# A change to a kernel

A Trainium2 kernel in raw Bass. Each change is traced through the code before it is run; then its result is given, and at the end why.

## The inputs

From the reference program:

~~~python
kernel_name = 'mk_gnn_ffn_d2_gnn_r8_e4cc66'
~~~

The reference program's inputs, by name, type and shape:

~~~text
x: float32 [6250, 256]
src: int32 [200000]
dst: int32 [200000]
L0_gnn_W1: float32 [256, 512]
L0_gnn_b1: float32 [512]
L0_gnn_W2: float32 [512, 256]
L0_gnn_b2: float32 [256]
L0_ffn_Wr: float32 [256, 8]
L0_ffn_br: float32 [8]
L0_ffn_W1: float32 [8, 256, 256]
L0_ffn_b1: float32 [8, 256]
L0_ffn_g1: float32 [8, 256]
L0_ffn_be1: float32 [8, 256]
L0_ffn_m1: float32 [8, 256]
L0_ffn_v1: float32 [8, 256]
L0_ffn_W2: float32 [8, 256, 256]
L0_ffn_b2: float32 [8, 256]
L0_ffn_g2: float32 [8, 256]
L0_ffn_be2: float32 [8, 256]
L0_ffn_m2: float32 [8, 256]
L0_ffn_v2: float32 [8, 256]
L0_ffn_Wo: float32 [8, 256, 256]
L0_ffn_bo: float32 [8, 256]
L1_gnn_W_fc: float32 [4, 256, 64]
L1_gnn_W_al: float32 [4, 64, 1]
L1_gnn_W_ar: float32 [4, 64, 1]
L1_gnn_W_res: float32 [4, 256, 64]
L1_ffn_Wr: float32 [256, 8]
L1_ffn_br: float32 [8]
L1_ffn_W1: float32 [8, 256, 512]
L1_ffn_b1: float32 [8, 512]
L1_ffn_W2: float32 [8, 512, 256]
L1_ffn_b2: float32 [8, 256]
L1_ffn_gamma: float32 [256]
L1_ffn_beta: float32 [256]
~~~

## The kernel

This version passes the check below. Parts that the changes do not touch are left out, as marked.

~~~python
from contextlib import ExitStack
import concourse.bass as bass
from concourse import mybir
F32 = mybir.dt.float32
BF16 = mybir.dt.bfloat16
I32 = mybir.dt.int32
U32 = mybir.dt.uint32
ALU = mybir.AluOpType
ACT = mybir.ActivationFunctionType
AX = mybir.AxisListType
F32R = mybir.dt.float32r
P = 128
N = 6250
E = 200000
D = 256
KD = D // P
NB = -(-N // P)
LAST = N - (NB - 1) * P
NP = NB * P
G = 2
# ... lines 21 to 23 left out
SLOTS = 8
ROUNDS = -(-STEPS // SLOTS)
LOTS = SLOTS * G
ASLOTS = 16
# ... lines 28 to 37 left out
HEADS, DO = 4, 64
# ... lines 39 to 43 left out
SB = 7
NSB = NB // SB
TOK = SB * P
HALF = TOK // 2
X1, F1 = 8, 512
TOP = 2
# ... lines 50 to 53 left out
        self.sem, self.base, self.n, self.outer = sem, 0, 0, []
    def done(self, instruction, by=1):
        instruction.then_inc(self.sem, by)
        self.n += by
    def enter(self, i, per_round):
        self.outer.append((self.base, self.n, per_round))
        self.base, self.n = self.base + self.n + i * per_round, 0
    def leave(self, rounds):
        base, n, per_round = self.outer.pop()
        assert self.n == per_round, (self.sem, self.n, per_round)
        self.base, self.n = base, n + rounds * per_round
# ... lines 65 to 73 left out
    def sb(self, name, shape, dtype=F32):
        return self.ctx.enter_context(self.nc.sbuf_tensor(f"{self.stage}_{name}", shape, dtype))
    def ps(self, name, shape, dtype=F32):
        return self.ctx.enter_context(self.nc.psum_tensor(f"{self.stage}_{name}", shape, dtype))
    def sem(self, name):
        self.used.append(self.nc.alloc_semaphore(name=f"{self.stage}_{name}"))
        return self.used[-1]
    def sems(self, name, n):
        return [self.sem(f"{name}{i}") for i in range(n)]
# ... lines 83 to 86 left out
def spread(ap, shape):
    return ap.to_broadcast(shape)
# ... lines 89 to 119 left out
        part = s.sb("part", [P, TABLE, NB])
        block_of = s.sb("block_of", [P, TABLE])
        before = s.sb("before", [P, TABLE])
# ... lines 123 to 127 left out
        stats = s.sb("stats", [P, NB, 6])
        aggr = s.sb("aggr", [P, NB, 2])
        std = s.sb("std", [P, NB])
        rstd = s.sb("rstd", [P, NB])
        eps = s.sb("eps", [P, 1])
# ... lines 133 to 153 left out
        order = s.sem("order")
# ... lines 155 to 226 left out
            def _(act):
                act.wait_ge(stats_done, 1)
                act.activation(std[:, :], aggr[:, :, 1], ACT.Sqrt, bias=eps[:, 0:1]).then_inc(std_done, 1)
            @block.tensor
            def _(pe):
                pe.wait_ge(ends_compared, 1)
                pe.wait_ge(consts, 4)
                pe.matmul(row_ps[:, :], ends_before[:, :], keep.ones[0:ER, 0:1], start=True, stop=True).then_inc(row_found, 1)
                pe.wait_ge(start_ready, 1)
                pe.matmul(total[:, :], keep.ones[0:NB + 1, :], diagonal[:, :], start=True, stop=True).then_inc(summed, 1)
# ... lines 237 to 239 left out
                def then(instruction):
                    seq.done(instruction)
                    dve.wait_ge(order, seq.now)
# ... lines 243 to 314 left out
        cols = s.sb("cols", [P, SLOTS, G, 2], I32)
# ... lines 316 to 336 left out
        order = s.sem("order")
        turn = s.sem("turn")
        with nc.Block() as block:
            @block.sync
            def _(sp):
                regs = registers(sp, "scat_first", SLOTS)
                with sp.Fori(0, ROUNDS) as i:
                    firsts = step_values(sp, regs, keep.step_edge, i, E)
                    for u, first in enumerate(firsts):
                        sp.wait_ge(lists_free, i * SLOTS + u + 1)
                        sp.sem_inc(turn, 1)
                        sp.dma_start(cols[:, u, :, :].rearrange("p g t -> p (g t)"),
                                     keep.pair_list[bass.ds(first, STEP), :].rearrange("(p g) t -> p (g t)", g=G)
                                     ).then_inc(cols_in[u], 16)
                        sp.dma_start(rows[:, u, :], keep.src_list[bass.ds(first, STEP)].partition_broadcast(P)
                                     ).then_inc(rows_in[u], 16)
# ... lines 353 to 355 left out
                def then(instruction):
                    seq.done(instruction)
                    dve.wait_ge(order, seq.now)
# ... lines 359 to 471 left out
        eps = s.sb("eps", [P, 1])
# ... lines 473 to 493 left out
        order = s.sem("order")
# ... lines 495 to 542 left out
            def _(act):
                act.wait_ge(w1_turned, 1)
                for k in range(KD):
                    act.copy(w1t[:, :, k * P:(k + 1) * P], w1t_ps[k][:, :, :]).then_inc(w1t_ready, 1)
                act.wait_ge(var_ready, 1)
                act.wait_ge(norms_in, 160)
                act.activation(root[:, :, :], norms[:, :, 3, :], ACT.Sqrt, bias=eps[0:2 * X0, 0:1]).then_inc(root_ready, 1)
# ... lines 550 to 552 left out
                def then(instruction):
                    seq.done(instruction)
                    dve.wait_ge(order, seq.now)
# ... lines 556 to 598 left out
def turn_blocks(j):
    return range(2 * j, min(2 * j + 2, SB))
def mixture(nc, io, keep):
    with ExitStack() as ctx:
# ... lines 603 to 607 left out
        xt = s.sb("xt", [P, KD, TOK])
        xt_parts = [s.sb(f"xt_{n}", [P, KD, TOK]) for n in ("high", "low")]
        hidden = s.sb("hidden", [P, KD, TOK])
        h1_parts = [s.sb(f"h1_{n}", [P, KD, TOK]) for n in ("high", "low")]
        h2_parts = [s.sb(f"h2_{n}", [P, KD, TOK]) for n in ("high", "low")]
        weights = s.sb("weights", [P, 3, KD, D])
        weights_parts = [s.sb(f"weights_{n}", [P, 2, 3, KD, D]) for n in ("high", "low")]
        rows = s.sb("rows", [P, SB, GROW])
        residual = s.sb("residual", [P, SB, ROW])
        stats = [s.sb(f"stats{n}", [P, SB, 6]) for n in range(2)]
        aggr = [s.sb(f"aggr{n}", [P, SB, 2]) for n in range(2)]
        std = [s.sb(f"std{n}", [P, SB]) for n in range(2)]
        rstd = [s.sb(f"rstd{n}", [P, SB]) for n in range(2)]
        eps = s.sb("eps", [P, 1])
        logits = s.sb("logits", [P, SB, X0])
        gate = s.sb("gate", [P, SB, X0])
# ... lines 624 to 628 left out
        turn = [s.ps(f"turn{n}", [P, 512]) for n in range(2)]
        wide = [s.ps(f"wide{n}", [P, 512]) for n in range(4)]
        sums = [s.ps(f"sums{n}", [P, 512]) for n in range(2)]
        h_in = s.sem("h_in")
        parts_in = s.sem("parts_in")
        h_ready = s.sem("h_ready")
# ... lines 635 to 639 left out
        wide_full = s.sem("wide_full")
        sums_full = s.sem("sums_full")
        sums_free = s.sems("sums_free", 2)
        aggr_ready = s.sems("aggr_ready", 2)
# ... lines 644 to 652 left out
        xt_ready = s.sem("xt_ready")
        xt_high = s.sem("xt_high")
        xt_low = s.sem("xt_low")
# ... lines 656 to 663 left out
        order = s.sem("order")
        pause = s.sem("pause")
# ... lines 666 to 672 left out
        with nc.Block() as block:
# ... lines 674 to 734 left out
            def _(pool):
                low = lambda part, whole, high: pool.tensor_tensor(part.bitcast(F32R), whole, high, ALU.subtract)
                def split_weights(q, n, slot, nth):
                    pool.wait_ge(weights_high, nth + 1)
                    high, part = (weights_parts[m][:, slot, n, :, :] for m in range(2))
                    low(part, weights[:, n, :, :], high).then_inc(weights_low, 1)
                def split_h1(q):
                    for part in range(2):
                        for k in range(KD):
                            cols = slice(part * HALF, (part + 1) * HALF)
                            pool.wait_ge(h1_high, q * 4 + part * 2 + k + 1)
                            low(h1_parts[1][:, k, cols], hidden[:, k, cols], h1_parts[0][:, k, cols]).then_inc(h1_low, 1)
                def split_input(n):
                    for j in range(4):
                        cols = slice(2 * j * P, 2 * j * P + len(turn_blocks(j)) * P)
                        pool.wait_ge(xt_high, n * 4 + j + 1)
                        low(xt_parts[1][:, :, cols], xt[:, :, cols], xt_parts[0][:, :, cols]).then_inc(xt_low, 1)
                def add_parts(n, j, blocks, loads, done):
# ... lines 753 to 755 left out
                    for k in range(SUMS - 1):
                        here = bass.ds(j * 2, blocks)
# ... lines 758 to 804 left out
            def _(pe):
                pe.sem_inc(turn_full, 1)
                pe.sem_inc(sums_full, 1)
                def turn_over(half, c, tile, ready=None, first=0):
                    for j in range(4):
                        for b in turn_blocks(j):
                            if ready is not None:
                                pe.wait_ge(ready, first + b + 1)
                            if b == 2 * j:
                                pe.wait_ge(turn_free[(c + j) % 2], unused(half, c + j))
                            for k in range(KD):
                                at0 = (k * 2 + b - 2 * j) * P
                                last = pe.transpose(turn[(c + j) % 2][:, at0:at0 + P], tile[:, b, k * P:(k + 1) * P], keep.ident[:, :])
                        last.then_inc(turn_full, 1)
# ... lines 819 to 840 left out
                def product(out, left, right):
                    terms = [(l, r, k) for k in range(KD) for l, r in ((0, 0), (0, 1), (1, 0))]
                    for n, (l, r, k) in enumerate(terms):
                        last = pe.matmul(out, left(l, k).bitcast(F32R), right(r, k).bitcast(F32R),
                                         start=(n == 0), stop=(n == len(terms) - 1))
                    return last
# ... lines 847 to 916 left out
            def _(act):
                act.sem_inc(a1_taken, 1)
                act.sem_inc(h2_ready, 4)
                def copy_turns(half, c, tile, ready, before):
                    for j in range(4):
                        t = c + j
                        width = len(turn_blocks(j)) * P
                        act.wait_ge(turn_full, full(half, t))
                        act.copy(tile[:, :, 2 * j * P:2 * j * P + width],
                                 turn[t % 2][:, :].rearrange("p (k n) -> p k n", k=KD)[:, :, 0:width]).then_inc(ready, 1)
                        act.wait_ge(ready, before + j + 1)
                        act.sem_inc(turn_free[t % 2], 1)
# ... lines 929 to 1000 left out
            def _(dve):
                seq = Tally(order)
                def then(instruction):
                    seq.done(instruction)
                    dve.wait_ge(order, seq.now)
# ... lines 1006 to 1011 left out
                def node(i, b):
# ... lines 1013 to 1034 left out
                def high(part, whole):
                    return dve.tensor_copy(part.bitcast(F32R), whole)
# ... lines 1037 to 1044 left out
                def split_h1(q, tiles=range(4)):
                    for part in range(2):
                        for k in range(KD):
                            if part * 2 + k not in tiles:
                                continue
                            cols = slice(part * HALF, (part + 1) * HALF)
# ... lines 1051 to 1053 left out
                def split_h2(q):
                    for part in range(2):
                        cols = slice(part * HALF, (part + 1) * HALF)
# ... lines 1057 to 1063 left out
                def split_input(n):
                    for j in range(4):
                        cols = slice(2 * j * P, 2 * j * P + len(turn_blocks(j)) * P)
                        dve.wait_ge(xt_ready, n * 4 + j + 1)
                        dve.sem_inc(pause, 1)
                        high(xt_parts[0][:, :, cols], xt[:, :, cols]).then_inc(xt_high, 1)
# ... lines 1070 to 1093 left out
                def add_expert(i, j, e, half, c0, blocks=range(SB)):
                    for b in blocks:
# ... lines 1096 to 1098 left out
                        dve.scalar_tensor_tensor(x, sums[c % 2][:, 0:D].rearrange("p (b d) -> p b d", b=1),
                                                 gate[:, b, bass.ds(j * 2 + e, 1)], x, ALU.mult, ALU.add).then_inc(sums_free[c % 2], 1)
                def take_a(i):
# ... lines 1102 to 1104 left out
                    dve.sem_inc(pause, 1)
                    dve.tensor_copy(keep.node[:, bass.ds(i * SB, SB), 0:HEADS], residual[:, :, 0:HEADS]).then_inc(a1_taken, 1)
                def super_block(i, last=False):
                    dve.sem_inc(pause, 1)
# ... lines 1109 to 1161 left out
                dve.wait_ge(a1_taken, NSB + 1)
                dve.wait_ge(node_ready, 1)
                a1, low = keep.node[:, :, 0:HEADS], keep.node[:, :, HEADS:2 * HEADS]
# ... lines 1165 to 1168 left out
def pipeline(eng, stages, registers_of=None):
    def run(i, us, first=False, last=False):
# ... lines 1171 to 1176 left out
    run(0, range(ASLOTS), first=True)
# ... lines 1178 to 1183 left out
    run(AROUNDS, range(max(lag for _, lag in stages)), last=True)
def attend(nc, io, keep):
    with ExitStack() as ctx:
        s = Scope(nc, ctx, "att")
        cols = s.sb("cols", [P, ASLOTS, G, 2], I32)
# ... lines 1189 to 1193 left out
        terms = s.sb("terms", [P, ASLOTS, G, 2, HEADS])
        scores = s.sb("scores", [P, ASLOTS, G, HEADS])
        warmed = s.sb("warmed", [P, 1])
# ... lines 1197 to 1199 left out
        cols_in = s.sems("cols_in", ASLOTS)
        rows_in = s.sems("rows_in", MASKS)
        row_in = s.sems("row_in", ASLOTS)
# ... lines 1203 to 1212 left out
        order = s.sem("order")
        turn = s.sem("turn")
# ... lines 1215 to 1218 left out
        class Blocks:
# ... lines 1220 to 1222 left out
            def load(self, i):
                back, n = self.back, len(self.regs)
                if isinstance(i, int):
                    first, n = (0, ASLOTS) if i == 0 else (i * ASLOTS - back, back)
# ... lines 1227 to 1236 left out
        with nc.Block() as block:
            @block.sync
            def _(sp):
                regs = registers(sp, "att_first", ASLOTS)
                with sp.Fori(0, AROUNDS) as i:
                    firsts = step_values(sp, regs, keep.step_edge, i, E)
                    for u, first in enumerate(firsts):
                        sp.wait_ge(terms_ready, upto(i, u + ASLOTS - MASKS))
                        sp.sem_inc(turn, 1)
# ... lines 1246 to 1251 left out
            def _(pool):
                with pool.Fori(0, AROUNDS) as i:
                    for u in range(ASLOTS):
                        pool.wait_ge(cols_in[u], i * 16 + 16)
                        pool.wait_ge(summed, upto(i, u))
                        pool.sem_inc(turn, 1)
                        for g in range(G):
                            pool.indirect_dma_start(
                                out=gathered[:, u, g, :], out_offset=None, in_=keep.rows_dram[:, :],
                                in_offset=bass.IndirectOffsetOnAxis(ap=cols[:, u, g, 0:1], axis=0)).then_inc(row_in[u], 16)
# ... lines 1262 to 1264 left out
            def _(dve):
# ... lines 1266 to 1269 left out
                blocks = Blocks(dve, "att_dve", 5)
                def make_masks(i, u):
                    m = u % MASKS
                    dve.wait_ge(cols_in[u], slot_use(i, u) * 16)
                    dve.tensor_scalar(dst_in[:, u, :], cols[:, u, :, 1], keep.block_base[:, blocks[u]],
                                      None, ALU.subtract).then_inc(order, 1)
                    dve.wait_ge(rows_in[m], slot_use(i, u, MASKS) * 16)
                    dve.wait_ge(summed, upto(i, u + ASLOTS - MASKS))
                    dve.tensor_scalar(to_edge[:, m, :, :], rows[:, m, :].rearrange("p (q g) -> p g q", g=G),
                                      keep.node_id[:, blocks[u]], None, ALU.is_equal).then_inc(masks_ready, 1)
                    dve.wait_ge(order, upto(i, u))
# ... lines 1281 to 1283 left out
                def make_terms(i, u):
# ... lines 1285 to 1287 left out
                    dve.tensor_tensor(terms[:, at, :, :, :].rearrange("p g t h -> p g (t h)"),
                                      node_ps[u % TILES][:, 0:G * 2 * HEADS].rearrange("p (g c) -> p g c", g=G),
                                      gathered[:, at, :, D:GROW], ALU.add).then_inc(terms_ready, 1)
# ... lines 1291 to 1295 left out
                def weigh(i, u):
# ... lines 1297 to 1299 left out
                    dve.tensor_tensor(row, row, spread(gathered[:, at, 0, D:ROW].rearrange("p (h o) -> p h o", o=1), [P, HEADS, DO]),
                                      ALU.mult).then_inc(lot0_ready, 1)
                def add(i, u):
                    dve.wait_ge(summed, upto(i, u) + ASLOTS)
                    dve.wait_ge(added, upto(i, u) - 1 + TILES)
                    here = acc[:, blocks[u], :]
                    dve.tensor_tensor(here, sums_ps[u % TILES][:, 0:ROW].rearrange("p (b d) -> p b d", b=1), here,
                                      ALU.add).then_inc(added, 1)
# ... lines 1308 to 1310 left out
            def _(act):
                act.activation(warmed[:, :], keep.ones[:, 0:1], ACT.Exp).then_inc(turn, 1)
# ... lines 1313 to 1325 left out
            def _(pe):
                pe.sem_inc(summed, ASLOTS)
                pe.sem_inc(terms_ready, ASLOTS)
                blocks = Blocks(pe, "att_pe", 0)
# ... lines 1330 to 1346 left out
def finish_attention(nc, io, keep):
    with ExitStack() as ctx:
# ... lines 1349 to 1351 left out
        stats = s.sb("stats", [P, NB, 6])
        aggr = s.sb("aggr", [P, NB, 2])
        std = s.sb("std", [P, NB])
        rstd = s.sb("rstd", [P, NB])
        eps = s.sb("eps", [P, 1])
        acc, xn = keep.xn, keep.xn
        total = s.ps("total", [P, D])
        residual_in = s.sems("residual_in", 2)
        divided = s.sem("divided")
        outs_ready = s.sem("outs_ready")
        aggr_ready = s.sem("aggr_ready")
# ... lines 1363 to 1365 left out
        order = s.sem("order")
        pause = s.sem("pause")
        with nc.Block() as block:
            @block.sync
            def _(sp):
                for i in range(NSB):
                    if i >= 2:
                        sp.wait_ge(outs_ready, i - 1)
                    sp.dma_start(residual[:, i % 2, :, :], keep.residual_dram[i * TOK:(i + 1) * TOK, :].rearrange("(b p) d -> p b d", p=P)
                                 ).then_inc(residual_in[i % 2], 16)
            @block.gpsimd
            def _(pool):
                for i in range(NSB):
                    pool.wait_ge(divided, i + 1)
                    pool.wait_ge(residual_in[i % 2], i // 2 * 16 + 16)
                    here = slice(i * SB, (i + 1) * SB)
                    pool.tensor_tensor(acc[:, here, 0:D], acc[:, here, 0:D], residual[:, i % 2, :, :], ALU.add).then_inc(outs_ready, 1)
            @block.vector
            def _(dve):
                seq = Tally(order)
                def then(instruction):
                    seq.done(instruction)
                    dve.wait_ge(order, seq.now)
# ... lines 1389 to 1392 left out
                def divide(i):
                    here = slice(i * SB, (i + 1) * SB)
# ... lines 1395 to 1399 left out
                for i in range(NSB):
# ... lines 1401 to 1403 left out
                    here = slice(i * SB, (i + 1) * SB)
# ... lines 1405 to 1410 left out
                    last.then_inc(aggr_ready, 1)
                    dve.wait_ge(std_ready, i + 1)
                    then(dve.reciprocal(rstd[:, here], std[:, here]))
                    for b in range(i * SB, (i + 1) * SB):
                        last = dve.tensor_scalar(xn[:, b, 0:D], keep.x[:, b, :], aggr[:, b, 0:1], rstd[:, b:b + 1],
                                                 ALU.subtract, ALU.mult)
# ... lines 1417 to 1420 left out
            def _(act):
                for i in range(NSB):
                    act.wait_ge(aggr_ready, i + 1)
                    here = slice(i * SB, (i + 1) * SB)
                    act.activation(std[:, here], aggr[:, here, 1], ACT.Sqrt, bias=eps[:, 0:1]).then_inc(std_ready, 1)
            @block.tensor
            def _(pe):
                for b in range(NB):
                    rows = P if b < NB - 1 else LAST
                    if b % SB == 0:
                        pe.wait_ge(normed, b // SB + 1)
                    last = pe.matmul(total[:, :], keep.ones[0:rows, :], xn[0:rows, b, 0:D], start=(b == 0), stop=(b == NB - 1))
                last.then_inc(summed, 1)
def route(nc, io, keep):
    with ExitStack() as ctx:
# ... lines 1436 to 1438 left out
        turned = s.sb("turned", [P, KD, P])
# ... lines 1440 to 1442 left out
        over = s.sb("over", [P, X1])
        left = s.sb("left", [P, X1])
        first = s.sb("first", [P, X1])
        peak = s.sb("peak", [P, TOP])
        low = s.sb("low", [P, 1])
        one = s.sb("one", [P, 1])
# ... lines 1449 to 1454 stand in the diff
        turned_over = s.sem("turned_over")
        turned_ready = s.sem("turned_ready")
        logits_ready = s.sem("logits_ready")
        exp_in = s.sem("exp_in")
        exp_out = s.sem("exp_out")
# ... lines 1460 to 1465 stand in the diff
            def _(sp):
                sp.dma_start(wr[:, :, :], io["L1_ffn_Wr"].rearrange("(k p) e -> p k e", p=P)).then_inc(params_in, 16)
                sp.dma_start(br[:, :], io["L1_ffn_br"].partition_broadcast(P)).then_inc(params_in, 16)
                sp.dma_start(keep.gamma[:, :], io["L1_ffn_gamma"].partition_broadcast(P)).then_inc(params_in, 16)
                sp.dma_start(keep.beta[:, :], io["L1_ffn_beta"].partition_broadcast(P)).then_inc(params_in, 16)
                sp.wait_ge(chosen_ready, TOP)
                regs = registers(sp, "route_expert", TOP)
# ... lines 1473 to 1482 stand in the diff
            @block.tensor
            def _(pe):
                for k in range(KD):
                    last = pe.transpose(turned_ps[:, k, :], keep.node_sum[:, k * P:(k + 1) * P], keep.ident[:, :])
                last.then_inc(turned_over, 1)
                pe.wait_ge(turned_ready, 1)
                pe.wait_ge(params_in, 64)
# ... lines 1490 to 1495 stand in the diff
                act.activation(p[:, :], left[:, :], ACT.Exp).then_inc(exp_out, 1)
                act.wait_ge(exp_in, 2)
                act.activation(p[:, :], left[:, :], ACT.Exp).then_inc(exp_out, 1)
                act.wait_ge(exp_in, 3)
                act.activation(gate[:, :], peak[:, :], ACT.Exp).then_inc(exp_out, 1)
            @block.vector
            def _(dve):
                seq = Tally(order)
                def then(instruction):
                    seq.done(instruction)
                    dve.wait_ge(order, seq.now)
                def softmax(out, x, shifted, nth):
                    then(dve.tensor_reduce(low[:, :], x, AX.X, ALU.max))
                    dve.tensor_scalar(shifted, x, low[:, 0:1], None, ALU.subtract).then_inc(exp_in, 1)
                    dve.wait_ge(exp_out, nth)
                    then(dve.tensor_reduce(low[:, :], out, AX.X, ALU.add))
                    then(dve.reciprocal(low[:, :], low[:, :]))
                    then(dve.tensor_scalar(out, out, low[:, 0:1], None, ALU.mult))
                dve.wait_ge(turned_over, 1)
                dve.tensor_scalar(turned[:, :, :], turned_ps[:, :, :], 1.0 / N, None, ALU.mult).then_inc(turned_ready, 1)
                dve.wait_ge(logits_ready, 1)
                dve.wait_ge(params_in, 64)
                then(dve.tensor_tensor(left[:, :], logits_ps[:, :], br[:, :], ALU.add))
                softmax(p[:, :], left[:, :], left[:, :], 1)
                then(dve.tensor_scalar(load[:, :], p[:, :], float(N), None, ALU.mult))
                then(dve.reciprocal(scale[:, :], load[:, :]))
                then(dve.tensor_scalar(scale[:, :], scale[:, :], CAPACITY, 1.0, ALU.mult, ALU.subtract))
                then(dve.tensor_scalar(over[:, :], load[:, :], CAPACITY, None, ALU.is_gt))
                then(dve.tensor_tensor(scale[:, :], scale[:, :], over[:, :], ALU.mult))
                then(dve.scalar_tensor_tensor(left[:, :], scale[:, :], 1.0, p[:, :], ALU.add, ALU.mult))
                softmax(p[:, :], left[:, :], left[:, :], 2)
                lanes = keep.lane[:, 0:X1]
                for j in range(TOP):
                    then(dve.tensor_reduce(peak[:, j:j + 1], p[:, :], AX.X, ALU.max))
                    then(dve.tensor_scalar(over[:, :], p[:, :], peak[:, j:j + 1], None, ALU.is_ge))
                    then(dve.scalar_tensor_tensor(first[:, :], lanes, float(X1), over[:, :], ALU.subtract, ALU.mult))
                    then(dve.tensor_reduce(one[:, :], first[:, :], AX.X, ALU.min))
                    dve.tensor_scalar(chosen[:, j:j + 1], one[:, :], float(X1), None, ALU.add).then_inc(chosen_ready, 1)
                    if j + 1 < TOP:
# ... lines 1535 to 1570 stand in the diff
        scaled = s.sem("scaled")
        out_ready = s.sem("out_ready")
# ... lines 1573 to 1688 stand in the diff
        keep = Kept()
        keep.x = s.sb("x", [P, NB, D])
        keep.step_edge = s.sb("step_edge", [1, TABLE * P], I32)
        keep.step_block = s.sb("step_block", [1, TABLE * P], I32)
        keep.lane = s.sb("lane", [P, P])
        keep.ident = s.sb("ident", [P, P])
        keep.below = s.sb("below", [P, P], BF16)
        keep.ones = s.sb("ones", [P, P])
        keep.node_id = s.sb("node_id", [P, NB])
        keep.block_base = s.sb("block_base", [P, NB])
        keep.spare_row = s.sb("spare_row", [P, 1])
        keep.node = s.sb("node", [P, NB, 2 * HEADS])
        keep.a2_bound = s.sb("a2_bound", [P, HEADS])
        keep.added = s.sems("added", LOTS)
        keep.rows_dram = nc.dram_tensor("rows_dram", [NP, GROW], F32, kind="Internal").ap()
        keep.residual_dram = nc.dram_tensor("residual_dram", [NP, D], F32, kind="Internal").ap()
        keep.src_list = nc.dram_tensor("src_list", [E + STEP], I32, kind="Internal").ap()
        keep.dst_list = nc.dram_tensor("dst_list", [E + STEP], I32, kind="Internal").ap()
        keep.pair_list = nc.dram_tensor("pair_list", [E + STEP, 2], I32, kind="Internal").ap()
        keep.table_dram = nc.dram_tensor("table_dram", [2, TABLE * P], I32, kind="Internal").ap()
        keep.partial = [nc.dram_tensor(f"partial{k}", [NP + P, D], F32, kind="Internal").ap() for k in range(SUMS)]
        with ExitStack() as ctx1:
            keep.xn = Scope(nc, ctx1, "first").sb("xn", [P, NB, ROW])
# ... lines 1712 to 1721 left out
            keep.proj = w.sb("proj", [P, KD, PROJ])
            if upto >= 2:
                fold_weights(nc, io, keep)
                mixture(nc, io, keep)
        keep.xn = s.sb("acc", [P, NB, ROW])
        if upto >= 3:
# ... lines 1728 to 1736 stand in the diff
            with ExitStack() as ctx4:
                keep.node_sum = Scope(nc, ctx4, "mean").sb("node_sum", [P, D])
                if upto >= 4:
                    finish_attention(nc, io, keep)
                if upto >= 5:
                    route(nc, io, keep)
# ... lines 1743 to 1745 left out
def kernel(**inputs):
# ... lines 1747 to 1750 left out
    io, arrays = {}, {}
    for name, value in inputs.items():
        arrays["in_" + name] = np.ascontiguousarray(value)
        io[name] = nc.dram_tensor("in_" + name, value.shape, mybir.dt.from_np(arrays["in_" + name].dtype),
                                           kind="ExternalInput").ap()
    io["out"] = nc.dram_tensor("out", [N, D], F32, kind="ExternalOutput").ap()
    program(nc, io)
    return run_bass_kernel_spmd(nc, [arrays], core_ids=[0]).results[0]["out"]
~~~

## The check

Each version is built for the chip and then run in the instruction-level simulator with its race detector on. The run must end, and the outputs must be finite and agree with the reference within bounds. A version can fail by a data race, a semaphore race, a deadlock, NaN or inf, wrong values, a read of memory that it has not written, or a refusal by the build. The simulator fills memory that was never written with NaN and refuses most reads of bytes that still belong to an earlier tile. The race detector takes semaphore waits and drains, with what follows from them, as order. Queue order serves between TensorE's matmuls and transposes, except in the row-tile case below; on another engine it does not order a compute instruction's write after an earlier compute instruction's read, whatever the distance. It also counts as data races, when nothing orders them, two engines on one PSUM bank and 32-partition quadrant, reads included; two matmuls from different row tiles of one tiling mode into one bank and quadrant; and two Pool instructions in which different Q7 cores both read or both write the same 16 partitions, the cores being counted from each operand's start partition. A wait on an engine's compute instruction covers its earlier compute instructions. Most reads of SBUF or PSUM bytes last written under another tensor's name are refused, padding included.

## Change 1, to the kernel above

~~~diff
--- before.py
+++ after.py
@@ -1449,6 +1449,8 @@
         gate = s.sb("gate", [P, TOP])
         chosen = s.sb("chosen", [P, TOP], I32)
         b2 = s.sb("b2", [P, TOP, D])
+        ew1 = s.sb("ew1", [P, TOP, KD, F1])
+        ew2 = s.sb("ew2", [P, TOP, F1 // P, D])
         turned_ps = s.ps("turned_ps", [P, KD, P])
         logits_ps = s.ps("logits_ps", [P, X1])
         params_in = s.sem("params_in")
@@ -1460,6 +1462,8 @@
         chosen_ready = s.sem("chosen_ready")
         w1_in = s.sem("w1_in")
         w2_in = s.sem("w2_in")
+        w1_high = s.sem("w1_high")
+        w1_low = s.sem("w1_low")
         order = s.sem("order")
         with nc.Block() as block:
             @block.sync
@@ -1473,10 +1477,10 @@
                 sp.load(regs, chosen[0:1, 0:TOP])
                 for j, r in enumerate(regs):
                     expert = bass.ds(sp.snap(r, min_val=0, max_val=X1 - 1), 1)
-                    sp.dma_start(keep.ew1[:, j, :, :], io["L1_ffn_W1"][expert, :, :].rearrange("e (k p) f -> p (e k) f", p=P)).then_inc(w1_in, 16)
+                    sp.dma_start(ew1[:, j, :, :], io["L1_ffn_W1"][expert, :, :].rearrange("e (k p) f -> p (e k) f", p=P)).then_inc(w1_in, 16)
                     with nc.allow_non_contiguous_dma(reason="512 words"):
                         sp.dma_start(keep.eb1[:, j, :], io["L1_ffn_b1"][expert, :].rearrange("e (c p) -> p (e c)", p=P)).then_inc(w1_in, 16)
-                    sp.dma_start(keep.ew2[:, j, :, :], io["L1_ffn_W2"][expert, :, :].rearrange("e (c p) d -> p (e c) d", p=P)).then_inc(w2_in, 16)
+                    sp.dma_start(ew2[:, j, :, :], io["L1_ffn_W2"][expert, :, :].rearrange("e (c p) d -> p (e c) d", p=P)).then_inc(w2_in, 16)
                     sp.dma_start(b2[:, j, :], io["L1_ffn_b2"][expert, :].rearrange("e d -> (e d)").partition_broadcast(P)).then_inc(w2_in, 16)
                 sp.wait_ge(w1_in, 32 * TOP)
                 sp.wait_ge(params_in, 64)
@@ -1490,6 +1494,12 @@
                 for k in range(KD):
                     last = pe.matmul(logits_ps[:, :], turned[:, k, :], wr[:, k, :], start=(k == 0), stop=(k == KD - 1))
                 last.then_inc(logits_ready, 1)
+            @block.gpsimd
+            def _(pool):
+                pool.wait_ge(w1_high, 1)
+                pool.tensor_tensor(keep.ew1_parts[1][:, :, :, :].bitcast(F32R), ew1[:, :, :, :], keep.ew1_parts[0][:, :, :, :],
+                                   ALU.subtract).then_inc(w1_low, 1)
+                pool.wait_ge(w1_low, 1)
             @block.scalar
             def _(act):
                 act.wait_ge(exp_in, 1)
@@ -1535,36 +1545,47 @@
                         then(dve.tensor_scalar(first[:, :], first[:, :], one[:, 0:1], None, ALU.is_equal))
                         then(dve.scalar_tensor_tensor(p[:, :], first[:, :], -2.0, p[:, :], ALU.mult, ALU.add))
                 softmax(gate[:, :], peak[:, :], peak[:, :], 3)
+                dve.wait_ge(w1_in, 32 * TOP)
+                dve.tensor_copy(keep.ew1_parts[0][:, :, :, :].bitcast(F32R), ew1[:, :, :, :]).then_inc(w1_high, 1)
                 dve.wait_ge(w2_in, 32 * TOP)
                 for j in range(TOP):
-                    seq.done(dve.tensor_scalar(keep.ew2[:, j, :, :], keep.ew2[:, j, :, :], gate[:, j:j + 1], None, ALU.mult))
+                    high_part, low_part, whole = keep.ew2_parts[0][:, j, :, :], keep.ew2_parts[1][:, j, :, :], ew2[:, j, :, :]
+                    then(dve.tensor_scalar(whole, whole, gate[:, j:j + 1], None, ALU.mult))
+                    then(dve.tensor_copy(high_part.bitcast(F32R), whole))
+                    seq.done(dve.tensor_tensor(low_part.bitcast(F32R), whole, high_part, ALU.subtract))
                     seq.done(dve.tensor_scalar(b2[:, j, :], b2[:, j, :], gate[:, j:j + 1], None, ALU.mult))
                 dve.wait_ge(order, seq.now)
                 then(dve.tensor_tensor(keep.eb2[:, :], b2[:, 0, :], b2[:, 1, :], ALU.add))
 CH = F1 // P
+WIDE1 = 2 * CH
 def experts(nc, io, keep):
     with ExitStack() as ctx:
         s = Scope(nc, ctx, "ex")
         xt = s.sb("xt", [P, KD, TOK])
-        h = s.sb("h", [P, TOP, CH, TOK])
-        z = s.sb("z", [P, SB, D])
+        xt_parts = [s.sb(f"xt_{n}", [P, KD, TOK]) for n in ("high", "low")]
+        hidden = s.sb("hidden", [P, CH, HALF])
+        h_parts = [s.sb(f"h_{n}", [P, CH, TOK]) for n in ("high", "low")]
         stats = s.sb("stats", [P, SB, 6])
         aggr = s.sb("aggr", [P, SB, 2])
         std = s.sb("std", [P, SB])
         rstd = s.sb("rstd", [P, SB])
         eps = s.sb("eps", [P, 1])
-        warmed = s.sb("warmed", [P, 1])
         turn = [s.ps(f"turn{n}", [P, KD, 2 * P]) for n in range(2)]
-        wide = [s.ps(f"wide{n}", [P, 512]) for n in range(4)]
+        wide = [s.ps(f"wide{n}", [P, 512]) for n in range(CH)]
         sums = [s.ps(f"sums{n}", [P, 512]) for n in range(2)]
         xn = keep.xn
         turned = s.sem("turned")
         xt_ready = s.sem("xt_ready")
+        xt_high = s.sem("xt_high")
+        xt_low = s.sem("xt_low")
         wide_full = s.sem("wide_full")
         h_ready = s.sem("h_ready")
+        h_high = s.sem("h_high")
+        h_low = s.sems("h_low", 2)
         sums_full = s.sem("sums_full")
         z_ready = s.sem("z_ready")
-        biased = s.sem("biased")
+        with_bias = s.sem("with_bias")
+        with_beta = s.sem("with_beta")
         aggr_ready = s.sem("aggr_ready")
         std_ready = s.sem("std_ready")
         z_normed = s.sem("z_normed")
@@ -1573,116 +1594,194 @@
         stored = s.sem("stored")
         order = s.sem("order")
         pause = s.sem("pause")
-        HW = TOP * CH * 2
+        def loop(eng, body):
+            body(0, True, False)
+            with eng.Fori(1, NSB - 1) as i:
+                body(i, False, False)
+            body(NSB - 1, False, True)
+        def turn_cols(j):
+            return slice(2 * j * P, 2 * j * P + len(turn_blocks(j)) * P)
+        def half_cols(half):
+            return slice(half * HALF, (half + 1) * HALF)
         with nc.Block() as block:
             @block.sync
             def _(sp):
-                for i in range(NSB):
+                def body(i, first, last):
                     sp.wait_ge(out_ready, i + 1)
-                    if i < NSB - 1:
-                        sp.dma_start(io["out"][i * TOK:(i + 1) * TOK, :].rearrange("(b p) d -> p b d", p=P),
-                                     keep.x[:, i * SB:(i + 1) * SB, :]).then_inc(stored, 16)
-                    else:
-                        sp.dma_start(io["out"][i * TOK:(NB - 1) * P, :].rearrange("(b p) d -> p b d", p=P),
-                                     keep.x[:, i * SB:NB - 1, :]).then_inc(stored, 16)
-                        sp.dma_start(io["out"][(NB - 1) * P:N, :], keep.x[0:LAST, NB - 1, :]).then_inc(stored, 16)
+                    if not first and not last:
+                        sp.sem_inc(pause, 1)
+                    blocks = SB - 1 if last else SB
+                    sp.dma_start(io["out"][bass.ds(i * TOK, blocks * P), :].rearrange("(b p) d -> p b d", p=P),
+                                 keep.x[:, bass.ds(i * SB, blocks), :]).then_inc(stored, 16)
+                loop(sp, body)
+                sp.dma_start(io["out"][(NB - 1) * P:N, :], keep.x[0:LAST, NB - 1, :]).then_inc(stored, 16)
                 sp.wait_ge(stored, 16 * (NSB + 1))
             @block.tensor
             def _(pe):
-                pe.sem_inc(wide_full, 1)
-                for i in range(NSB):
+                pe.sem_inc(xt_ready, 2)
+                pe.sem_inc(h_ready, CH)
+                pe.sem_inc(z_ready, 2)
+                def product(out, left, right, slices):
+                    terms = [(l, r, k) for k in range(slices) for l, r in ((0, 0), (0, 1), (1, 0))]
+                    for n, (l, r, k) in enumerate(terms):
+                        last = pe.matmul(out, left(l, k).bitcast(F32R), right(r, k).bitcast(F32R),
+                                         start=(n == 0), stop=(n == len(terms) - 1))
+                    return last
+                def turn_over(i):
                     for j in range(4):
-                        t = i * 4 + j
-                        if t >= 2:
-                            pe.wait_ge(xt_ready, t - 1)
+                        pe.wait_ge(xt_ready, i * 4 + j + 1)
                         for b in turn_blocks(j):
                             for k in range(KD):
                                 at0 = (b - 2 * j) * P
-                                last = pe.transpose(turn[t % 2][:, k, at0:at0 + P], xn[:, i * SB + b, k * P:(k + 1) * P], keep.ident[:, :])
+                                last = pe.transpose(turn[j % 2][:, k, at0:at0 + P],
+                                                    xn[:, bass.ds(i * SB + b, 1), k * P:(k + 1) * P].rearrange("p b d -> p (b d)"),
+                                                    keep.ident[:, :])
                         last.then_inc(turned, 1)
-                    pe.wait_ge(xt_ready, 4 * i + 4)
+                def body(i, first, last):
+                    pe.wait_ge(xt_low, i * 4 + 4)
                     for e in range(TOP):
-                        for c in range(CH):
-                            for half in range(2):
-                                t = i * HW + (e * CH + c) * 2 + half
-                                if t >= 4:
-                                    pe.wait_ge(h_ready, t - 3)
-                                for k in range(KD):
-                                    last = pe.matmul(wide[t % 4][:, 0:HALF], keep.ew1[:, e, k, c * P:(c + 1) * P],
-                                                     xt[:, k, half * HALF:(half + 1) * HALF], start=(k == 0), stop=(k == KD - 1))
-                                last.then_inc(wide_full, 1)
-                    pe.wait_ge(h_ready, (i + 1) * HW)
-                    for b in range(SB):
-                        t = i * SB + b
-                        if t >= 2:
-                            pe.wait_ge(z_ready, t - 1)
-                        for e in range(TOP):
+                        q = i * TOP + e
+                        for half in range(2):
                             for c in range(CH):
-                                last = pe.matmul(sums[t % 2][:, 0:D], h[:, e, c, b * P:(b + 1) * P], keep.ew2[:, e, c, :],
-                                                 start=(e == 0 and c == 0), stop=(e == TOP - 1 and c == CH - 1))
-                        last.then_inc(sums_full, 1)
+                                pe.wait_ge(h_ready, q * WIDE1 + half * CH + c + 1)
+                                product(wide[c][:, 0:HALF], lambda l, k: keep.ew1_parts[l][:, e, k, c * P:(c + 1) * P],
+                                        lambda r, k: xt_parts[r][:, k, half_cols(half)], KD).then_inc(wide_full, 1)
+                        if e == TOP - 1 and not last:
+                            turn_over(i + 1)
+                        for b in range(SB):
+                            if b * P < HALF:
+                                pe.wait_ge(h_low[0], (q + 1) * CH)
+                            if (b + 1) * P > HALF:
+                                pe.wait_ge(h_low[1], (q + 2) * CH)
+                            pe.wait_ge(z_ready, q * SB + b + 1)
+                            product(sums[(e * SB + b) % 2][:, 0:D], lambda l, c: h_parts[l][:, c, b * P:(b + 1) * P],
+                                    lambda r, c: keep.ew2_parts[r][:, e, c, :], CH).then_inc(sums_full, 1)
+                turn_over(0)
+                loop(pe, body)
             @block.scalar
             def _(act):
-                for i in range(NSB):
+                act.sem_inc(h_low[1], CH)
+                def copy_turns(i):
                     for j in range(4):
-                        t = i * 4 + j
-                        width = len(turn_blocks(j)) * P
-                        act.wait_ge(turned, t + 1)
-                        if i >= 1:
-                            act.wait_ge(wide_full, i * HW + 1)
-                        act.copy(xt[:, :, 2 * j * P:2 * j * P + width], turn[t % 2][:, :, 0:width]).then_inc(xt_ready, 1)
+                        act.wait_ge(turned, i * 4 + j + 1)
+                        act.copy(xt[:, :, turn_cols(j)], turn[j % 2][:, :, 0:len(turn_blocks(j)) * P]).then_inc(xt_ready, 1)
+                def body(i, first, last):
                     for e in range(TOP):
-                        for c in range(CH):
-                            for half in range(2):
-                                t = i * HW + (e * CH + c) * 2 + half
-                                act.wait_ge(wide_full, t + 2)
-                                if i >= 1:
-                                    act.wait_ge(sums_full, i * SB)
-                                act.activation(h[:, e, c, half * HALF:(half + 1) * HALF], wide[t % 4][:, 0:HALF], ACT.Gelu,
+                        q = i * TOP + e
+                        for half in range(2):
+                            for c in range(CH):
+                                act.wait_ge(h_low[1 - half], q * CH + c + 1)
+                                act.wait_ge(wide_full, q * WIDE1 + half * CH + c + 1)
+                                act.activation(hidden[:, c, :], wide[c][:, 0:HALF], ACT.Gelu,
                                                bias=keep.eb1[:, e, c:c + 1]).then_inc(h_ready, 1)
+                    if not last:
+                        copy_turns(i + 1)
                     act.wait_ge(aggr_ready, i + 1)
                     act.activation(std[:, :], aggr[:, :, 1], ACT.Sqrt, bias=eps[:, 0:1]).then_inc(std_ready, 1)
+                copy_turns(0)
+                loop(act, body)
             @block.gpsimd
             def _(pool):
-                for i in range(NSB):
-                    here = slice(i * SB, (i + 1) * SB)
-                    wide_row = lambda ap: spread(ap.rearrange("p (b d) -> p b d", b=1), [P, SB, D])
-                    pool.wait_ge(turned, 4 * i + 4)
-                    pool.tensor_tensor(xn[:, here, 0:D], xn[:, here, 0:D], wide_row(keep.eb2[:, :]), ALU.add).then_inc(biased, 1)
-                    pool.tensor_tensor(keep.x[:, here, :], keep.x[:, here, :], wide_row(keep.beta[:, :]), ALU.add).then_inc(biased, 1)
+                wide_row = lambda ap: spread(ap.rearrange("p (b d) -> p b d", b=1), [P, SB, D])
+                def super_row(tile, i):
+                    return tile[:, bass.ds(i * SB, SB), 0:D]
+                def split_input(i):
+                    for j in range(4):
+                        cols = turn_cols(j)
+                        pool.wait_ge(xt_high, i * 4 + j + 1)
+                        pool.tensor_tensor(xt_parts[1][:, :, cols].bitcast(F32R), xt[:, :, cols], xt_parts[0][:, :, cols],
+                                           ALU.subtract).then_inc(xt_low, 1)
+                def split_first_half(q):
+                    for c in range(CH):
+                        pool.wait_ge(h_high, q * WIDE1 + c + 1)
+                        pool.tensor_tensor(h_parts[1][:, c, half_cols(0)].bitcast(F32R), hidden[:, c, :], h_parts[0][:, c, half_cols(0)],
+                                           ALU.subtract).then_inc(h_low[0], 1)
+                def finish(i):
+                    z, x = super_row(xn, i), super_row(keep.x, i)
                     pool.wait_ge(z_normed, i + 1)
-                    pool.tensor_tensor(z[:, :, :], z[:, :, :], wide_row(keep.gamma[:, :]), ALU.mult).then_inc(scaled, 1)
+                    pool.sem_inc(pause, 1)
+                    pool.tensor_tensor(z, z, wide_row(keep.gamma[:, :]), ALU.mult).then_inc(scaled, 1)
                     pool.wait_ge(scaled, i + 1)
-                    pool.wait_ge(biased, 2 * i + 2)
-                    pool.tensor_tensor(keep.x[:, here, :], keep.x[:, here, :], z[:, :, :], ALU.add).then_inc(out_ready, 1)
+                    pool.wait_ge(with_beta, i + 1)
+                    pool.sem_inc(pause, 1)
+                    pool.tensor_tensor(x, x, z, ALU.add).then_inc(out_ready, 1)
+                def body(i, first, last):
+                    split_first_half(i * TOP)
+                    pool.wait_ge(turned, i * 4 + 4)
+                    pool.sem_inc(pause, 1)
+                    pool.tensor_tensor(super_row(xn, i), super_row(xn, i), wide_row(keep.eb2[:, :]), ALU.add).then_inc(with_bias, 1)
+                    if not first:
+                        finish(i - 1)
+                    split_first_half(i * TOP + 1)
+                    pool.sem_inc(pause, 1)
+                    pool.tensor_tensor(super_row(keep.x, i), super_row(keep.x, i), wide_row(keep.beta[:, :]), ALU.add).then_inc(with_beta, 1)
+                    if not last:
+                        split_input(i + 1)
+                split_input(0)
+                loop(pool, body)
+                finish(NSB - 1)
             @block.vector
             def _(dve):
                 seq = Tally(order)
                 def then(instruction):
                     seq.done(instruction)
                     dve.wait_ge(order, seq.now)
-                then(dve.memset(eps[:, :], 1e-5))
-                for i in range(NSB):
-                    dve.wait_ge(biased, 2 * i + 1)
-                    if i >= 1:
-                        dve.wait_ge(out_ready, i)
+                def high(part, whole):
+                    dve.sem_inc(pause, 1)
+                    return dve.tensor_copy(part.bitcast(F32R), whole)
+                def split_input(i):
+                    for j in range(4):
+                        dve.wait_ge(xt_ready, i * 4 + j + 1 + 2)
+                        high(xt_parts[0][:, :, turn_cols(j)], xt[:, :, turn_cols(j)]).then_inc(xt_high, 1)
+                def split_hidden(q):
+                    for half in range(2):
+                        cols = half_cols(half)
+                        for c in range(CH):
+                            t = half * CH + c
+                            dve.wait_ge(h_ready, q * WIDE1 + t + 1 + CH)
+                            high(h_parts[0][:, c, cols], hidden[:, c, :]).then_inc(h_high, 1)
+                            if half:
+                                dve.wait_ge(h_high, q * WIDE1 + t + 1)
+                                dve.tensor_tensor(h_parts[1][:, c, cols].bitcast(F32R), hidden[:, c, :], h_parts[0][:, c, cols],
+                                                  ALU.subtract).then_inc(h_low[1], 1)
+                def body(i, first, last):
+                    one = lambda b: xn[:, bass.ds(i * SB + b, 1), 0:D]
+                    def z_stats(b):
+                        dve.wait_ge(z_ready, (i * TOP + 1) * SB + b + 1 + 2)
+                        dve.sem_inc(pause, 1)
+                        seq.done(dve.bn_stats(stats[:, b, :], one(b)))
+                    for e in range(TOP):
+                        q = i * TOP + e
+                        split_hidden(q)
+                        if e == 0:
+                            dve.wait_ge(with_bias, i + 1)
+                        elif not last:
+                            split_input(i + 1)
+                        for b in range(SB):
+                            dve.wait_ge(sums_full, q * SB + b + 1)
+                            dve.tensor_tensor(one(b), sums[(e * SB + b) % 2][:, 0:D].rearrange("p (b d) -> p b d", b=1), one(b),
+                                              ALU.add).then_inc(z_ready, 1)
+                            if e == TOP - 1 and b:
+                                z_stats(b - 1)
+                    z_stats(SB - 1)
+                    dve.wait_ge(order, seq.now)
+                    dve.sem_inc(pause, 1)
                     for b in range(SB):
-                        t = i * SB + b
-                        dve.wait_ge(sums_full, t + 1)
-                        dve.tensor_tensor(z[:, b, :], sums[t % 2][:, 0:D], xn[:, t, 0:D], ALU.add).then_inc(z_ready, 1)
-                        if b:
-                            dve.wait_ge(z_ready, t)
-                            last = dve.bn_stats(stats[:, b - 1, :], z[:, b - 1, :])
-                    dve.wait_ge(z_ready, (i + 1) * SB)
-                    then(dve.bn_stats(stats[:, SB - 1, :], z[:, SB - 1, :]))
-                    for b in range(SB):
-                        last = dve.bn_aggr(aggr[:, b, :], stats[:, b, :])
-                    last.then_inc(aggr_ready, 1)
+                        end = dve.bn_aggr(aggr[:, b, :], stats[:, b, :])
+                    end.then_inc(aggr_ready, 1)
                     dve.wait_ge(std_ready, i + 1)
                     then(dve.reciprocal(rstd[:, :], std[:, :]))
                     for b in range(SB):
-                        last = dve.tensor_scalar(z[:, b, :], z[:, b, :], aggr[:, b, 0:1], rstd[:, b:b + 1], ALU.subtract, ALU.mult)
-                    last.then_inc(z_normed, 1)
+                        end = dve.tensor_scalar(one(b), one(b), aggr[:, b, 0:1], rstd[:, b:b + 1], ALU.subtract, ALU.mult)
+                    end.then_inc(z_normed, 1)
+                then(dve.memset(eps[:, :], 1e-5))
+                split_input(0)
+                body(0, True, False)
+                with dve.Fori(1, NSB - 1) as i:
+                    seq.enter(i - 1, SB + 1)
+                    body(i, False, False)
+                    seq.leave(NSB - 2)
+                body(NSB - 1, False, True)
 def program(nc, io, upto=5):
     with ExitStack() as ctx:
         s = Scope(nc, ctx, "keep")
@@ -1728,9 +1827,9 @@
             attend(nc, io, keep)
         with ExitStack() as ctx3:
             w = Scope(nc, ctx3, "last")
-            keep.ew1 = w.sb("ew1", [P, TOP, KD, F1])
+            keep.ew1_parts = [w.sb(f"ew1_{n}", [P, TOP, KD, F1]) for n in ("high", "low")]
             keep.eb1 = w.sb("eb1", [P, TOP, F1 // P])
-            keep.ew2 = w.sb("ew2", [P, TOP, F1 // P, D])
+            keep.ew2_parts = [w.sb(f"ew2_{n}", [P, TOP, F1 // P, D]) for n in ("high", "low")]
             keep.eb2 = w.sb("eb2", [P, D])
             keep.gamma = w.sb("gamma", [P, D])
             keep.beta = w.sb("beta", [P, D])
~~~

### Trace

1. Diff in order.
   - `route`: new staging `ew1`, `ew2`; semaphores `w1_high`, `w1_low`; SP's DMAs go to staging. A Pool block subtracts, and DVE makes the high part of W1 and both parts of W2.
   - `experts`, tensors: `xt_parts`, `hidden`, `h_parts` replace `h`, `z`, `warmed`. PSUM keeps turn 2, wide 4, sums 2. New semaphores are `xt_high`, `xt_low`, `h_high`, `h_low[2]`, `with_bias`, `with_beta`.
   - `experts`, code: all five engines run trip 0, `Fori(1, 6)`, trip 6. Expert sums now add in place into `xn`.
   - `program`: `ew1_parts`, `ew2_parts`.

2. Space in `experts`, with ROW about 260. `keep.x` 50176 and `xn` about 50960 give 101136. Weight parts 2·8192 + 2·8192 = 32768. `xt` 7168, `xt_parts` 14336, `hidden` 7168, `h_parts` 28672 total 57344. Biases, gamma and beta are about 3.1 KB, and kept constants, with TABLE about 7, about 11 KB. The sum is near 205300 against about 212,800, a margin above 5 KiB. The exact TABLE line is left out. PSUM is eight 2 KiB banks, which exactly fits.

3. Route. Does anyone read weight parts before they are written? `w1_in` gets 2·2·16 = 64, and DVE waits for 64 before `tensor_copy(... ew1_parts[0])`, which increments `w1_high`. Pool waits 1, then writes `ew1_parts[1]`, and waits on `w1_low`. For W2, `then` waits separate scaling, copy and subtraction; the last is counted in `seq` and waited on before the final add. `gate` was finished by a `then` in `softmax`. Pool operands are all SBUF, starting at partition 0, with three free dims. Closed.

4. Turning over, t = 4i+j. PE adds 2 to `xt_ready` and waits `i * 4 + j + 1`, so the ACT count must be at least t−1. Bank `turn[j%2]` was last copied as t−2, the (t−1)th copy. At t=0 and 1 the wait passes on PE's own 2; at t=2 it needs one copy; at t=27 it needs 26. DVE waits the same with +2, so it needs the copy t itself. Can PE's and ACT's increments be confused? ACT increments only after `turned`, which PE raises after its `sem_inc`. That fixes the order.

5. Reuse of `xt`. ACT's `copy_turns(i+1)` overwrites what DVE and Pool read in `split_input(i)`. PE's `pe.wait_ge(xt_low, i * 4 + 4)` comes before `turn_over(i+1)`, and `xt_low` follows Pool's read, which followed `xt_high`. ACT waits for `turned`, so the chain is complete. Reuse of `xt_parts`: DVE calls `split_input(i+1)` after `split_hidden(2i+1)`, whose last wait on `h_ready` is for ≥ 8q+8+4. ACT has then seen all eight wide products, so PE's reads are finished. Pool writes the low part only after `xt_high`.

6. Wide banks, t = 8q+4·half+c. PE starts `h_ready` at 4 and waits t+1, hence ACT count t−3, exactly the activation of t−4 on the same bank. DVE waits t+1+4, the activation of t. ACT waits `wide_full` t+1 with no offset. All agree for t=0, t=4 and t=111.

7. `hidden` holds one half. Could ACT overwrite it too soon? For half 0 ACT waits `h_low[1]` ≥ 4q+c+1, with ACT's initial 4: q=0 passes at once, q=1 needs DVE's subtraction of chunk c, half 1, q=0. That increment covers DVE's earlier high copy. For half 1 it waits `h_low[0]` ≥ 4q+c+1, Pool's subtraction of this q, which itself waited on `h_high`, hence after DVE's read. Both readers are covered.

8. `h_parts` reuse: before `split_hidden(q)` DVE has waited `sums_full` ≥ 7q, all products of q−1. Pool's low writes follow `h_high`. PE for b=0..3 waits `h_low[0]` ≥ 4(q+1); for b=3..6, since 512 > 448, it waits `h_low[1]` ≥ 4(q+2), which is 4(q+1) real increments. Block 3 straddles and takes both.

9. Sums banks, t = 7q+b. The index `(e*SB+b)%2` equals t%2 since 14i is even. PE starts `z_ready` at 2 and waits t+1, so t−1 adds are complete, including t−2 on that bank. Does the second expert's in-place read of `one(b)` follow the first's write? The first add was t−7, contained in PE's wait, and `sums_full` carries it to DVE. The first expert's add waits for `with_bias`; Pool's bias add waits `turned` ≥ 4i+4, so PE's transposes of those rows are over.

10. Norm on DVE. `z_stats(b)` waits 7(2i+1)+b+1+2, precisely that add. Seven `seq.done` calls and one `then(reciprocal)` make SB+1 = 8. Before the loop the count is 1+8 = 9; trip i=1 has base 9, i=5 has 41; `leave(5)` gives 49, and the last trip ends at 57. Rows are normalised in place after `order`, with `aggr` covered by `std_ready`.

11. Could the next trip's `bn_aggr` or `reciprocal` overwrite `aggr` or `rstd` while the old `tensor_scalar` still reads, as queue order does not help there? Pool in body(i+1) runs `finish(i)`, waiting on `z_normed`, before `split_first_half(2(i+1)+1)`. That raises `h_low[0]`, on which ACT's half 1 waits, whose `h_ready` DVE waits on before its stats. Ordered. `stats` is covered by `aggr_ready` through `std_ready`.

12. Cycle search, trip 0. PE wide q=0 → ACT → DVE high → Pool low → ACT half 1 → DVE. Pool then adds the bias, DVE adds sums, PE goes on to wide q=1, then `turn_over(1)`. Its j=2 needs ACT's `copy_turns(1)`, reached after q=1 activations; those need Pool's `split_first_half(1)`, already reachable. DVE's `split_input(1)` waits only for those copies. PE's sums follow, then stats, ACT's sqrt and normalisation. In trip 1 Pool's `finish(0)` needs `z_normed` 1, which DVE gives before its own body(1). In the last trip turn-over and split are skipped by all four engines. No cycle.

13. Output. Pool waits on `scaled` and `with_beta` before the final add; `out_ready` reaches 7. SP stores rows 0–6143 in seven DMAs and 106 rows in one: 8·16 = 128, the final wait. The sum x + beta + gamma·z is unchanged. The three-term product drops only low·low.

14. Operands: `bn_stats` now takes a [P, 1, 256] view, and transposes merge a size-1 dimension by rearrange; the Trainium skill does not say how the builder treats these shapes. Partition steps and quadrants are sound. Wide outputs have 448 fp32 columns, within the one-bank limit given under "PSUM — Partial Sum Buffer".

15. Weighing: no fault was found. The riskiest new access is ACT's rewrite of the shared `hidden` between readers on DVE and Pool, closed by `act.wait_ge(h_low[1 - half], q * CH + c + 1)`. Residual risk lies in the view shapes and space. The forecast is a pass.

Verdict before the run: it passes the check (chance of passing: 82 in 100).

### Result

The version was refused by the build.

~~~text
AssertionError: a register-held lhsT / LDWEIGHTS address is not supported with float32 operands
  line 1660, in _: loop(pe, body)
  line 1600, in loop: body(i, False, False)
  line 1650, in body: turn_over(i + 1)
  line 1636, in turn_over: last = pe.transpose(turn[j % 2][:, k, at0:at0 + P],
~~~

## Trying a fix

The build refuses a float32 stationary operand whose address sits in a register. `pe.transpose` takes the `xn` slice as `lhsT`. `loop` calls `body(0, True, False)` first, so `turn_over(0)` and `turn_over(1)` have plain integers and pass. Then `eng.Fori(1, NSB - 1)` makes `i` a register value, `body(i, False, False)` calls `turn_over(i + 1)`, and `bass.ds(i * SB + b, 1)` puts the address of float32 `xn` in a register. The change's `loop(pe, body)` set this off, since the old PE code ran `for i in range(NSB)`. A repair can give PE's transposes constant addresses. Unrolling only PE's trips does so without a staging tile or new semaphores; its other stationary operands, `ew1_parts` and `h_parts`, already have constant addresses, and other engines issue no matmul.

~~~diff
--- before.py
+++ after.py
@@ -1658,5 +1658,6 @@
                                     lambda r, c: keep.ew2_parts[r][:, e, c, :], CH).then_inc(sums_full, 1)
                 turn_over(0)
-                loop(pe, body)
+                for i in range(NSB):
+                    body(i, i == 0, i == NSB - 1)
             @block.scalar
             def _(act):
~~~

Every `i` on PE becomes a Python integer, so all transposes and waits get constants, as `turn_over(1)` already did in the accepted first trip. Trips, flags, order and semaphore counts are those of `loop`, and no memory is added. PE's program grows to roughly 2000 instructions. The refusal may hide a second one in the ScalarE, Pool or DVE code, above all in `bn_stats` on the view `[P, 1, D]`. A pass is likelier than not. Chance of passing: 77 in 100.

The patched version passed the check.

The run confirms that constant addresses on PE end the refusal and that nothing it hid fails the check; the patched version was not run on a chip. The patch cures the fault for the check and adds no ordering. It gives up the `Fori` loop on PE alone. In the cause, "`loop` calls `body(0, True, False)` first, so `turn_over(0)`" is wrong: `turn_over(0)` stands before `loop(pe, body)`. No printed line shows another place to mend.

## Why change 1 failed

The deciding rule is the builder's: a float32 stationary operand needs an address known when the kernel is built. It comes from the message. The Trainium skill's TensorE page, which gives a transpose as `out = in.T @ identity`, accounts for the data tile's place as that operand. Before the change, each address was a constant, because the Python `range` ran on PE.

On a chip. The build refuses this version, so no program exists and nothing reaches a chip.

The trace in hindsight. Step 14 went wrong. It looked at the transpose's merged view only for its shape, then declared partition steps and quadrants sound. It never asked whether a loop register may form the address of a float32 stationary operand. Step 4 traced the same transposes by semaphore counts alone, and step 12 by cycles.

The printed code held a warning. The stationary operands of the new `product` calls have static addresses, as does the transpose in `mixture`, `tile[:, b, k * P:(k + 1) * P]`. Of the stationary operands in the new PE code of `experts`, only that of the transpose in `turn_over` has `i` in its address. Step 15 found no fault and forecast a pass, which was wrong. Calling the reuse of `hidden` the riskiest access drew attention away from the transpose, and the residual risk it named was view shapes and space, not register-held addresses. The counts in steps 4 to 10 and 13 hold on recount.

To carry over. When an unrolled Python loop becomes a hardware loop, list each TensorE operand whose address now contains the loop register. A float32 lhsT among them, the data tile of a transpose included, is refused by this builder.
